# A change to a kernel

A Trainium2 kernel in raw Bass. Each change is traced through the code before it is run; then its result is given, and at the end why.

## The inputs

From the reference program:

~~~python
kernel_name = 'mk_adaln_d1_jaxref_r8_4c14a4'
~~~

The reference program's inputs, by name, type and shape:

~~~text
L0_attn_x: float32 [8, 256, 128]
L0_attn_w_down_q: float32 [64, 128]
L0_attn_w_down_kv: float32 [64, 128]
L0_attn_w_up_q: float32 [1024, 64]
L0_attn_w_up_k: float32 [1024, 64]
L0_attn_w_up_v: float32 [1024, 64]
L0_attn_w_out: float32 [128, 1024]
L0_attn_ln_scale: float32 [128]
L0_attn_ln_bias: float32 [128]
L0_ffn_gate_w: float32 [64, 128]
L0_ffn_gate_bias: float32 [64]
L0_ffn_eg_w: float32 [64, 64, 128]
L0_ffn_eu_w: float32 [64, 64, 128]
L0_ffn_ed_w: float32 [64, 128, 64]
L0_ffn_sg_w: float32 [128, 128]
L0_ffn_su_w: float32 [128, 128]
L0_ffn_sd_w: float32 [128, 128]
L0_c: float32 [8, 128]
L0_wmod: float32 [128, 768]
~~~

## The kernel

This version passes the check below. Parts that the changes do not touch are left out, as marked.

~~~python
from contextlib import ExitStack
from itertools import count
import numpy as np
import concourse.bass as bass
from concourse import mybir
F32 = mybir.dt.float32
F32R = mybir.dt.float32r
ALU = mybir.AluOpType
ACT = mybir.ActivationFunctionType
AX = mybir.AxisListType
ds = bass.ds
P = 128
B, SEQ, D = 8, 256, 128
T = B * SEQ
NT = T // P
CH = 512
NCH = T // CH
H, DH, DL = 16, 64, 64
NP = H // 2
E, INTER, K_EXP = 64, 64, 6
G, K_GRP = 8, 4
NPAIR = 1 + E // 2
WCOL = 512
WVAL = 384
LN_EPS = 1e-5
QK_SCALE = DH ** -0.5
TAKEN = -3e38
FILLER = -2e38
SWAP = [i ^ 1 for i in range(32)]
def bcast(ap, axis, n):
    return ap.unsqueeze(axis).to_broadcast([*ap.shape[:axis], n, *ap.shape[axis:]])
def wait(eng, sem, value):
    if isinstance(value, int) and value <= 0:
        return
    eng.wait_ge(sem, value)
def chunks(eng):
    yield 0
    with eng.Fori(1, NCH - 1) as c:
        yield c
    yield NCH - 1
def batches(eng):
    yield 0
    yield 1
    with eng.Fori(2, B - 1) as b:
        yield b
    yield B - 1
def steps(eng):
    for b in batches(eng):
        for j in range(NP):
            yield b * NP + j, b, j
def later(b, j, by):
    if j + by < 0:
        return None if isinstance(b, int) and b == 0 else (b - 1, j + by + NP)
    if j + by >= NP:
        return None if isinstance(b, int) and b == B - 1 else (b + 1, j + by - NP)
    return b, j + by
def behind(b, by):
    return not isinstance(b, int) or b >= by
def pairs(eng):
    yield 0, 0, 1
    yield 1, 1, 2
    with eng.Fori(1, (NPAIR - 1) // 2) as i:
        yield 2 * i, 0, i + 1
        yield 2 * i + 1, 1, i + 2
    yield NPAIR - 1, 0, None
def adaln_kernel(nc, io, out):
    ctx = ExitStack()
    with ctx:
        attn_mem, ahead_mem, moe_mem = ExitStack(), ExitStack(), ExitStack()
        def sb(name, shape, dt=F32, where=ctx):
            return where.enter_context(nc.sbuf_tensor(name, shape, dt))
        def sem(name):
            return ctx.enter_context(nc.semaphore(name))
        x_sb = sb("x_sb", [P, NT, D])
        mod = sb("mod", [P, B, 6, D])
        ident = sb("ident", [P, P])
        gate_w = sb("gate_w", [P, E])
        gate_b = sb("gate_b", [P, E])
# ... lines 79 to 88 left out
        minus_half = sb("minus_half", [P, 4])
        h2_hi = sb("h2_hi", [P, T], F32R)
        h2_lo = sb("h2_lo", [P, T], F32R)
        comb_s = sb("comb_s", [P, T], F32R)
        h2_now = sb("h2_now", [P, 2, D])
        h2t_now = sb("h2t_now", [P, SEQ])
        scores = sb("scores", [P, 2, E + 8])
        chosen = sb("chosen", [P, 2, E + 8])
        grp = sb("grp", [P, 2, 2 * G])
        grp_chosen = sb("grp_chosen", [P, 2, 2 * G])
        grp_top = sb("grp_top", [P, 2, 8])
        grp_mask = sb("grp_mask", [P, 2, G])
        exp_top = sb("exp_top", [P, 2, 8])
        comb = sb("comb", [P, 2, E])
        comb_sum = sb("comb_sum", [P, 2])
        comb_inv = sb("comb_inv", [P, 2])
        comb_2 = sb("comb_2", [P, 2, 2 * E])
        combt_now = sb("combt_now", [P, SEQ])
        with attn_mem:
            def asb(name, shape, dt=F32, where=attn_mem):
                return sb(name, shape, dt, where)
            cq = asb("cq", [P, T], F32R)
            ckv = asb("ckv", [P, T], F32R)
# ... lines 112 to 143 left out
            def msb(name, shape, dt=F32):
                return sb(name, shape, dt, moe_mem)
# ... lines 146 to 152 left out
        ps = ctx.enter_context(nc.psum_tensor("ps", [P, 8, CH], F32))
# ... lines 154 to 161 left out
        side_ps = ps[:, 6, SEQ:2 * SEQ]
        acc = [ps[:, 4 + i, :] for i in range(4)]
        def ring(u, c, r):
            return ps[:, (3 * c + r) % 4, :]
# ... lines 166 to 205 left out
        def _(sp):
            sp.dma_start(c_t[:, :], io["c_t"]).then_inc(in_s["c_t"], 16)
            sp.dma_start(w_mod[:, :], io["w_mod"]).then_inc(in_s["w_mod"], 16)
            xv = io["x"].rearrange("(c t p) d -> c p t d", c=NCH, p=P)
            for c in range(NCH):
                sp.dma_start(x_sb[:, 4 * c:4 * c + 4, :], xv[c]).then_inc(in_x[c], 16)
            for name, tile in (("ident", ident), ("ln_col", ln_col), ("w_down", w_down), ("w_up", w_up),
                               ("rope", rope), ("wv_diag", wv_diag), ("wo_t", wo_t),
                               ("gate_w", gate_w)):
                t = tile[(slice(None),) * len(tile.shape)]
                sp.dma_start(t, io[name]).then_inc(in_s[name], 16)
            sp.dma_start(gate_b[:, :], io["gate_b"].to_broadcast([P, E])).then_inc(in_s["gate_b"], 16)
            for p, par, _ in pairs(sp):
                wait(sp, w_split, p - 1)
                sp.dma_start(w_raw[par][:, :], io["w_pairs"][ds(p, 1)].rearrange("o p n -> (o p) n")
                             ).then_inc(in_w[par], 16)
            ov = out.rearrange("(c t p) d -> c p t d", c=NCH, p=P)
            for c in range(NCH):
                sp.wait_ge(y_ready, c + 1)
                sp.dma_start(ov[c], y[c % 2][:, :, :]).then_inc(stored, 16)
                sp.wait_ge(stored, 16 * (c + 1))
        @block.tensor
        def _(pe):
            pe.wait_ge(c_spread, 1)
            pe.wait_ge(in_s["w_mod"], 16)
            for b in range(B):
                mm = pe.matmul(ps[:, b // 2, (b % 2) * 2 * D:(b % 2 + 1) * 2 * D], c_rep[:, b, :],
                               w_mod[:, 0:2 * D], start=True, stop=True)
                if b % 2:
                    mm.then_inc(mod_mm, 1)
            def other_rows(batches):
                for b in batches:
                    if b >= 6:
                        pe.wait_ge(mod_copied, b + 1)
                    pe.matmul(rows_ps[b], c_rep[:, b, :], w_mod[:, 2 * D:6 * D], start=True,
                              stop=True).then_inc(mod_mm, 1)
            other_rows(range(4))
            pe.wait_ge(in_s["ident"], 16)
            pe.wait_ge(in_s["w_down"], 16)
            pe.wait_ge(mod_copied, B // 2)
            def project(n, b, j):
                wait(pe, swap_ready, n - 1)
                for half, lat in ((0, cq), (1, ckv)):
                    for w in (w_up_hi, w_up_lo):
                        mm = pe.matmul(up_ps[j % 2][:, half * SEQ:(half + 1) * SEQ],
                                       w[:, half, j * P:(j + 1) * P], lat[:, ds(b * SEQ, SEQ)],
                                       start=(w is w_up_hi), stop=(w is w_up_lo))
                mm.then_inc(up_mm, 1)
            for c in chunks(pe):
                pe.wait_ge(hn_ready, 4 * c + 4)
                for k in range(4):
                    mm = pe.transpose(hT_ps[:, k * P:(k + 1) * P], hn[:, k, :], ident[:, :])
                mm.then_inc(hT_mm, 1)
                if isinstance(c, int) and c == NCH - 1:
                    pe.wait_ge(w_up_split, 4)
# ... lines 261 to 270 left out
                for k in range(4):
                    mm = pe.matmul(tok_ps[:, k * DL:(k + 1) * DL], hT[:, k * P:(k + 1) * P],
                                   w_down[:, 1, 0:DL], start=True, stop=True)
                mm.then_inc(lat_mm, 1)
                if isinstance(c, int) and c == 0:
                    other_rows(range(4, B))
                if isinstance(c, int) and c == NCH - 1:
# ... lines 278 to 280 left out
                    for j in range(NP):
                        mm = pe.matmul(ps[:, 6 + j // 4, (j % 4) * D:(j % 4 + 1) * D],
                                       wv_diag[:, j, :], wo_t[:, j, :], start=True, stop=True)
                    mm.then_inc(wvo_mm, 1)
            pe.wait_ge(cq_ready, NCH)
            pe.wait_ge(ckv_ready, NCH)
            pe.wait_ge(ckvt_ready, NCH)
            def score(n, b, j):
                pe.wait_ge(qk_ready, n + 1)
                for h in range(2):
                    wait(pe, exp_done, 4 * n - 2 + 2 * h)
                    r = slice(DH * h, DH * (h + 1))
                    for qh in range(2):
                        mm = pe.matmul(s_ps[:, 2 * h + qh, :], qk[j % 4][r, qh * P:(qh + 1) * P],
                                       qk[j % 4][r, SEQ:2 * SEQ], start=True, stop=True)
                    mm.then_inc(s_mm, 1)
            def turn(n, b, j):
                for h in range(2):
                    pe.wait_ge((probs0_ready, probs1_ready)[h], 2 * n + 2 if h == 0 else n + 1)
                    wait(pe, (t0_copied, t1_copied)[h], n)
                    for kh in range(2):
                        for qh in range(2):
                            at = kh * SEQ + qh * P
                            mm = pe.transpose(t_ps[h][:, at:at + P],
                                              probs[j % 2][:, 2 * h + qh, kh * P:(kh + 1) * P], ident[:, :])
                    mm.then_inc(t_mm, 1)
            def mix(n, b, j):
                pe.wait_ge(t0_copied, n + 1)
                pe.wait_ge(t1_copied, n + 1)
                pe.wait_ge(kv_ready, b + 1)
                wait(pe, mix_ready, n)
                for kh in range(2):
                    for h in range(2):
                        mm = pe.matmul(o_ps[DL * h:DL * (h + 1), 0:SEQ], kv_now[:, kh, :],
                                       probs_t[j % 2][:, h, kh * SEQ:(kh + 1) * SEQ],
                                       start=(kh == 0), stop=(kh == 1))
                mm.then_inc(pv_mm, 1)
            def finish(n, b, j):
                pe.wait_ge(mix_ready, n + 1)
                if isinstance(b, int) and b == 0 and j == 0:
                    pe.wait_ge(wvo_ready, 1)
                if j == 0:
                    wait(pe, fin_copied, b)
                for qh in range(2):
                    mm = pe.matmul(f_ps[:, qh * D:(qh + 1) * D], mix_t[j % 2][:, qh * P:(qh + 1) * P],
                                   w_vo[:, j, :], start=(j == 0 and qh == 0), stop=(j == NP - 1),
                                   skip_group_check=True)
                mm.then_inc(fin_mm, 1)
            def h2_turn(b):
                pe.wait_ge(h2_ready, b + 1)
                for k in range(2):
                    mm = pe.transpose(side_ps[:, k * P:(k + 1) * P], h2_now[:, k, :], ident[:, :])
                mm.then_inc(h2t_mm, 1)
            def route(b):
                pe.wait_ge(h2t_ready, b + 1)
                for k in range(2):
                    mm = pe.matmul(side_ps[:, k * E:(k + 1) * E], h2t_now[:, k * P:(k + 1) * P],
                                   gate_w[:, :], start=True, stop=True)
                mm.then_inc(logit_mm, 1)
            def comb_turn(b, to):
                pe.wait_ge(comb2_ready, b + 1)
                for k in range(2):
                    mm = pe.transpose(to[:, k * P:(k + 1) * P], comb_2[:, k, :], ident[:, :])
                mm.then_inc(combt_mm, 1)
            score(0, 0, 0)
            pe.wait_ge(in_s["gate_w"], 16)
            for n, b, j in steps(pe):
                side = None
                if j == 0 and behind(b, 2):
# ... lines 350 to 352 left out
                elif j == 6 and behind(b, 2):
                    pe.wait_ge(mix_ready, n - 1)
                    comb_turn(b - 2, side_ps)
                    side = (combt_ready, b - 1)
                elif j == 7 and behind(b, 1):
                    pe.wait_ge(mix_ready, n - 1)
                    h2_turn(b - 1)
                    side = (h2t_ready, b)
                for stage, by in ((score, 1), (mix, -1), (finish, -2), (project, 3), (turn, 0)):
                    at = later(b, j, by)
                    if stage is mix and side:
# ... lines 364 to 369 left out
            route(B - 2)
            def product(bank, w, par, cols, c, first=True, last=True):
                for a, x, k in ((w_hi, h2_hi, 0), (w_hi, h2_lo, 1), (w_lo, h2_hi, 2)):
                    mm = pe.matmul(bank, a[par][:, cols], x[:, c * CH:(c + 1) * CH],
                                   start=(k == 0), stop=(k == 2))
                return mm
            def down(u, c, par, first, last):
                pe.wait_ge(hlo_ready, u + 1)
                wcols = slice(256, 384)
                for a, x, k in ((w_hi, h_hi, 0), (w_hi, h_lo, 1), (w_lo, h_hi, 2)):
                    mm = pe.matmul(acc[c], a[par][:, wcols], x[c][:, :], start=(first and k == 0),
                                   stop=(last and k == 2), skip_group_check=True)
                mm.then_inc(down_mm, 1)
            pe.wait_ge(ones_ready, 2)
            for p, par, _ in pairs(pe):
                shared = isinstance(p, int) and p == 0
                pe.wait_ge(w_split, p + 1)
                for c in range(NCH):
                    u = p * NCH + c
                    wait(pe, he_ready, u - 1)
                    if shared:
                        pe.wait_ge(h2lo_ready, 2 * c + 2)
                    product(ring(u, c, 0), None, par, slice(0, 128), c).then_inc(gate_mm, 1)
                    if shared and c == 2:
                        pe.wait_ge(exp_ready, B - 1)
                        h2_turn(B - 1)
                    if shared and c == 3:
                        route(B - 1)
                    wait(pe, silu_ready, u)
                    product(ring(u, c, 1), None, par, slice(128, 256), c).then_inc(upx_mm, 1)
                    wait(pe, hu_ready, u)
                    if isinstance(p, int) and p == 1:
                        pe.wait_ge(combs_ready, 2 * c + 2)
                    right = ones[:, :] if shared else comb_s[:, c * CH:(c + 1) * CH]
                    pe.matmul(ring(u, c, 2), w_hi[par][:, 384:512], right, start=True,
                              stop=True).then_inc(sel_mm, 1)
                    if shared and c < 2:
                        continue
                    if isinstance(p, int) and p == 1 and c < 2:
                        if c == 1:
                            pe.wait_ge(combt_ready, B - 1)
                        comb_turn(B - 2 + c, ps[:, 7, c * SEQ:(c + 1) * SEQ])
                        if c == 0:
                            pe.wait_ge(exp_ready, B)
                        else:
                            pe.wait_ge(combt_ready, B)
                    if shared and c == 2:
# ... lines 417 to 419 left out
            U = NPAIR * NCH
            down(U - 2, 2, 0, False, True)
            down(U - 1, 3, 0, False, True)
            for c in range(NCH):
                pe.wait_ge(yt_ready, c + 1)
                for k in range(4):
                    mm = pe.transpose(ps[:, c, k * P:(k + 1) * P], y_t[c % 2][:, k * P:(k + 1) * P],
                                      ident[:, :])
                mm.then_inc(y_mm, 1)
        @block.vector
        def _(dve):
            word = count()
            def wait_by_memset(sem, value):
                dve.wait_ge(sem, value)
                at = next(word) % P
                dve.memset(unused[:, at:at + 1], 0.0)
            def layernorm_stats(src, k0, st, ag, rs, done, tiles=4):
                for k in range(tiles):
                    dve.bn_stats(stats[:, k0 + k, :], src(k)).then_inc(st, 1)
                wait_by_memset(st, tiles * done + tiles)
                for k in range(tiles):
                    dve.bn_aggr(mv[:, k0 + k, :], stats[:, k0 + k, :]).then_inc(ag, 1)
                dve.wait_ge(ag, tiles * done + tiles)
                dve.tensor_scalar(var_eps[:, k0:k0 + tiles], mv[:, k0:k0 + tiles, 1], LN_EPS, None,
                                  ALU.add).then_inc(rs[0], 1)
            def normalise(dst, src, k0, rs, done, ready, tiles=4):
                dve.wait_ge(rs[1], done + 1)
                for k in range(tiles):
                    dve.tensor_scalar(dst(k), src(k), mv[:, k0 + k, 0:1], rstd[:, k0 + k:k0 + k + 1],
                                      ALU.subtract, ALU.mult).then_inc(ready, 1)
# ... lines 450 to 452 left out
            def one_more(batches, row, copied):
                dve.wait_ge(mod_copied, copied)
                dve.tensor_scalar(mod[:, batches, row, :], mod[:, batches, row, :], 1.0, None, ALU.add
                                  ).then_inc(mod_one, 1)
            def latent_low(c):
                for bank, lat, hi, ready in ((0, cq, cq_hi, cq_ready), (1, ckv, ckv_hi, ckv_ready)):
                    dve.wait_ge(hi, c + 1)
                    dve.tensor_tensor(lat[DL:P, ds(c * CH, CH)], lat_ps[bank][DL:P, :],
                                      lat[DL:P, ds(c * CH, CH)], ALU.subtract).then_inc(ready, 1)
            def x_tile(c, k):
                return x_sb[:, ds(c * 4 + k, 1), :]
            def h0_tile(c, k):
                return h0[:, ds(c * 4 + k, 1), :]
            def stats_a(c):
                layernorm_stats(lambda k: x_tile(c, k), 0, st_a, ag_a, rs_a, c)
            def rotate(n, b, j):
                dve.wait_ge(up_mm, n + 1)
                wait(dve, qk_ready, n - 1)
                dve.tensor_tensor(scaled[j % 2][:, :].rearrange("p (a t) -> p a t", a=2),
                                  up_ps[j % 2].rearrange("p (a t) -> p a t", a=2),
                                  bcast(rope[:, 0, :], 1, 2), ALU.mult).then_inc(scaled_ready, 1)
                dve.stream_shuffle(swapped[j % 2][:, :], up_ps[j % 2], SWAP).then_inc(swap_ready, 1)
# ... lines 475 to 506 left out
            def gates(j):
# ... lines 508 to 518 left out
                else:
                    dve.wait_ge(size_ready, i + 1)
                    dve.scalar_tensor_tensor(gate, gate_size[:, :, :], 0.5, gate_sign[:, :, :],
                                             ALU.max, ALU.mult).then_inc(gate_ready, 1)
                    dve.wait_ge(gate_ready, i + 1)
            def maximum(n, b, j):
                for h in range(2):
                    rows = slice(2 * h, 2 * h + 2)
                    dve.wait_ge(s_mm, 2 * n + h + 1)
                    dve.tensor_reduce(row_max[j % 2][:, rows], s_ps[:, rows, :], AX.X, ALU.max
                                      ).then_inc(max_ready, 1)
                    dve.wait_ge(max_ready, 2 * n + h + 1)
                    dve.tensor_scalar(neg_max[j % 2][:, rows], row_max[j % 2][:, rows], -QK_SCALE, None,
                                      ALU.mult).then_inc(neg_ready, 1)
            def invert(n, b, j):
                dve.wait_ge(exp_done, 4 * n + 4)
                dve.reciprocal(inv_sum[j % 2][:, :], row_sum[j % 2][:, :]).then_inc(inv_ready, 1)
                dve.wait_ge(inv_ready, n + 1)
                for i in range(2):
                    dve.tensor_scalar(probs[j % 2][:, i, :], probs[j % 2][:, i, :],
                                      inv_sum[j % 2][:, i:i + 1], None, ALU.mult).then_inc(probs0_ready, 1)
            def output(b):
                dve.wait_ge(fin_mm, NP * b + NP)
                dve.wait_ge(x2_ready, b + 1)
                dve.tensor_tensor(att_y[:, :, :], f_ps.rearrange("p (t d) -> p t d", t=2),
                                  h0[:, ds(b * 2, 2), :], ALU.add).then_inc(fin_copied, 1)
            def h2_stats(b):
                wait_by_memset(x2_ready, b + 2)
                layernorm_stats(lambda k: x_sb[:, ds(2 * b + k, 1), :], 8, st_c, ag_c, rs_c, b, 2)
            def h2_scale(b):
                wait(dve, h2t_mm, b)
                normalise(lambda k: h2_now[:, k:k + 1, :], lambda k: x_sb[:, ds(2 * b + k, 1), :],
                          8, rs_c, b, nm_c, 2)
            def h2_shift(b):
                dve.wait_ge(nm_c, 2 * b + 2)
                dve.tensor_tensor(h2_now[:, :, :], h2_now[:, :, :],
                                  mod[:, ds(b, 1), 4, :].to_broadcast([P, 2, D]), ALU.mult
                                  ).then_inc(ml_c, 1)
                dve.wait_ge(ml_c, b + 1)
                dve.tensor_tensor(h2_now[:, :, :], h2_now[:, :, :],
                                  mod[:, ds(b, 1), 3, :].to_broadcast([P, 2, D]), ALU.add
                                  ).then_inc(h2_ready, 1)
            sc = scores[:, :, 0:E]
            by_group = sc.rearrange("p t (g e) -> p t g e", g=G)
            def group_scores(b):
                dve.wait_ge(exp_ready, b + 1)
                dve.tensor_scalar(sc, sc, 1.0, None, ALU.add).then_inc(plus_ready, 1)
                dve.wait_ge(plus_ready, b + 1)
                dve.reciprocal(sc, sc).then_inc(sig_ready, 1)
                dve.wait_ge(sig_ready, b + 1)
                dve.tensor_tensor(sc, sc, bcast(gate_b[:, :], 1, 2), ALU.add).then_inc(sc_ready, 1)
                dve.wait_ge(sc_ready, b + 1)
                dve.tensor_reduce(grp[:, :, 0:G], by_group, AX.X, ALU.max).then_inc(gm_ready, 1)
            def take(picked, top, of, n, keep, found, cleared, taken, b):
                for k in range(2):
                    dve.max(top[:, k, :], of[:, k, 0:n]).then_inc(found, 1)
                dve.wait_ge(found, 2 * b + 2)
                dve.memset(top[:, :, keep:8], FILLER).then_inc(cleared, 1)
                wait_by_memset(cleared, b + 1)
                for k in range(2):
                    dve.match_replace(picked[:, k, :], top[:, k, :], of[:, k, :], TAKEN
                                      ).then_inc(taken, 1)
            def choose_groups(b):
                wait_by_memset(gm_ready, b + 1)
                take(grp_chosen, grp_top, grp, G, K_GRP, gtop, gtop_set, gpick, b)
            def mask_groups(b):
                dve.wait_ge(gpick, 2 * b + 2)
                dve.tensor_scalar(grp_mask[:, :, :], grp_chosen[:, :, 0:G], TAKEN, None, ALU.is_equal
                                  ).then_inc(gmask_ready, 1)
                dve.wait_ge(gmask_ready, b + 1)
                dve.tensor_tensor(by_group, by_group,
                                  grp_mask[:, :, :].unsqueeze(3).to_broadcast([P, 2, G, E // G]),
                                  ALU.mult).then_inc(masked_ready, 1)
            def choose_experts(b):
                wait_by_memset(masked_ready, b + 1)
                take(chosen, exp_top, scores, E, K_EXP, etop, etop_set, epick, b)
            def weights_sum(b):
                dve.wait_ge(epick, 2 * b + 2)
                dve.scalar_tensor_tensor(comb[:, :, :], chosen[:, :, 0:E], TAKEN, sc, ALU.is_equal,
                                         ALU.mult).then_inc(comb_ready, 1)
                dve.wait_ge(comb_ready, b + 1)
                dve.tensor_reduce(comb_sum[:, :], comb[:, :, :], AX.X, ALU.add).then_inc(csum_ready, 1)
                dve.wait_ge(csum_ready, b + 1)
                dve.tensor_scalar(comb_sum[:, :], comb_sum[:, :], 1e-8, None, ALU.add).then_inc(ceps, 1)
                dve.wait_ge(ceps, b + 1)
                dve.reciprocal(comb_inv[:, :], comb_sum[:, :]).then_inc(cinv, 1)
            def expert_weights(b):
                dve.wait_ge(cinv, b + 1)
                wait(dve, combt_mm, b)
                for half in range(2):
                    ins = dve.tensor_tensor(comb_2[:, :, half * E:(half + 1) * E], comb[:, :, :],
                                            comb_inv[:, :].unsqueeze(2).to_broadcast([P, 2, E]),
                                            ALU.mult)
                ins.then_inc(comb2_ready, 1)
            def comb_low(b):
                dve.wait_ge(comb_hi, b + 1)
                cs = comb_s[E:P, ds(b * SEQ, SEQ)]
                dve.tensor_tensor(cs, combt_now[E:P, :], cs, ALU.subtract).then_inc(combs_ready, 1)
            maximum(0, 0, 0)
            invert(0, 0, 0)
            dve.wait_ge(in_s["gate_b"], 16)
            dve.wait_ge(filler_ready, 3)
            for n, b, j in steps(dve):
                if later(b, j, 1):
                    maximum(n + 1, *later(b, j, 1))
                if isinstance(b, int) and b == 0:
                    if j < 6:
                        gates(j)
                    elif j == 6:
                        one_more(slice(0, B), 4, B // 2 + B)
                        dve.wait_ge(mod_one, 3)
                    else:
                        dve.wait_ge(in_w[0], 16)
                        dve.tensor_copy(w_hi[0][:, :], w_raw[0][:, :]).then_inc(w_rounded, 1)
                for stage, when, by in ((group_scores, 0, 2), (choose_groups, 1, 2),
                                        (mask_groups, 2, 2), (choose_experts, 3, 2),
                                        (weights_sum, 4, 2), (expert_weights, 5, 2),
                                        (h2_shift, 6, 1), (comb_low, 7, 2)):
                    if j == when and behind(b, by):
                        stage(b - by)
                for stage, by in ((rotate, 3), (invert, 1)):
                    if later(b, j, by):
                        stage(n + by, *later(b, j, by))
                for stage, when, by in ((output, 1, 1), (h2_stats, 3, 1), (h2_scale, 5, 1)):
                    if j == when and behind(b, by):
                        stage(b - by)
            output(B - 1)
            group_scores(B - 2)
            choose_groups(B - 2)
            h2_stats(B - 1)
            def round_weights(par, value):
                dve.wait_ge(in_w[par], value)
                dve.tensor_copy(w_hi[par][:, :], w_raw[par][:, :]).then_inc(w_rounded, 1)
            for p, par, loads in pairs(dve):
                for c in range(NCH):
                    u = p * NCH + c
                    if c == 2 and loads is not None:
                        wait(dve, down_mm, NCH * p)
                        round_weights(1 - par, 16 * loads)
                    dve.wait_ge(upx_mm, u + 1)
                    dve.wait_ge(silu_ready, u + 1)
                    dve.tensor_tensor(h_u[c][:, :], ring(u, c, 1), silu_g[c][:, :], ALU.mult
                                      ).then_inc(hu_ready, 1)
                    for stage, when, b in ((group_scores, 4, 7), (choose_experts, 5, 7),
                                           (comb_low, 6, 7)):
                        if isinstance(u, int) and u == when:
                            stage(b)
                    dve.wait_ge(sel_mm, u + 1)
                    dve.wait_ge(hu_ready, u + 1)
                    wait(dve, hlo_ready, u - 3)
                    dve.tensor_tensor(h_e[c][:, :], ring(u, c, 2), h_u[c][:, :], ALU.mult
                                      ).then_inc(he_ready, 1)
                    for stage, when, b in ((h2_scale, 0, 7), (h2_shift, 0, 7), (mask_groups, 1, 6),
                                           (choose_experts, 2, 6), (weights_sum, 2, 6),
                                           (expert_weights, 3, 6),
                                           (choose_groups, 4, 7), (mask_groups, 4, 7),
                                           (weights_sum, 5, 7), (expert_weights, 5, 7),
                                           (comb_low, 5, 6)):
                        if isinstance(u, int) and u == when:
                            stage(b)
            for c in range(NCH):
                dve.wait_ge(y_mm, c + 1)
                wait(dve, stored, 16 * (c - 1))
# ... lines 682 to 689 left out
        def _(act):
# ... lines 691 to 696 left out
            def other_rows(batches):
                for b in batches:
                    act.wait_ge(mod_mm, B // 2 + b + 1)
                    act.copy(mod[:, b, 2:6, :].rearrange("p a d -> p (a d)"), rows_ps[b]
                             ).then_inc(mod_copied, 1)
# ... lines 702 to 721 left out
            def exponent(n, b, j):
                wait(act, t_mm, 2 * (n - 1))
                wait(act, inv_ready, n - 1)
                for i in range(4):
                    if i % 2 == 0:
                        act.wait_ge(neg_ready, 2 * n + i // 2 + 1)
                    act.activation(probs[j % 2][:, i, :], s_ps[:, i, :], ACT.Exp,
                                   bias=neg_max[j % 2][:, i:i + 1], scale=QK_SCALE,
                                   accum_out=row_sum[j % 2][:, i:i + 1]).then_inc(exp_done, 1)
            def copy_turned(n, b, j):
                wait(act, pv_mm, n - 1)
                for h in range(2):
                    act.wait_ge(t_mm, 2 * n + 1 + h)
                    act.copy(probs_t[j % 2][:, h, :], t_ps[h]).then_inc((t0_copied, t1_copied)[h], 1)
            def copy_mix(n, b, j):
                act.wait_ge(pv_mm, n + 1)
                wait(act, fin_mm, n - 1)
                act.copy(mix_t[j % 2][:, :], o_ps[:, 0:SEQ]).then_inc(mix_ready, 1)
            def copy_h2t(b):
                act.wait_ge(h2t_mm, b + 1)
                wait(act, logit_mm, b)
                wait(act, h2lo_ready, b)
                act.copy(h2t_now[:, :], side_ps).then_inc(h2t_ready, 1)
            def h2_high(b):
                act.wait_ge(h2t_ready, b + 1)
                act.copy(h2_hi[:, ds(b * SEQ, SEQ)], h2t_now[:, :]).then_inc(h2hi_ready, 1)
            def logit_exp(b):
                act.wait_ge(logit_mm, b + 1)
                wait(act, comb2_ready, b)
                act.activation(scores[:, :, 0:E], side_ps[:, 0:2 * E].rearrange("p (t e) -> p t e", e=E),
                               ACT.Exp, scale=-1.0).then_inc(exp_ready, 1)
            def latents_now(n, b):
                wait(act, pv_mm, n)
                act.copy(kv_now[:, :, :], ckv_tok[:, ds(b * 2, 2), :]).then_inc(kv_ready, 1)
            def copy_combt(b, of):
                act.wait_ge(combt_mm, b + 1)
                wait(act, combs_ready, b)
                act.copy(combt_now[:, :], of).then_inc(combt_ready, 1)
            def comb_high(b):
                act.wait_ge(combt_ready, b + 1)
                act.copy(comb_s[:, ds(b * SEQ, SEQ)], combt_now[:, :]).then_inc(comb_hi, 1)
            exponent(0, 0, 0)
            for n, b, j in steps(act):
                if j == 0 and behind(b, 2):
                    logit_exp(b - 2)
                elif j == 6 and behind(b, 2):
                    copy_combt(b - 2, side_ps)
                elif j == 7 and behind(b, 1):
                    copy_h2t(b - 1)
# ... lines 771 to 783 left out
            def silu(u, c):
                act.wait_ge(gate_mm, u + 1)
                wait(act, hu_ready, u - 3)
                act.activation(silu_g[c][:, :], ring(u, c, 0), ACT.Silu).then_inc(silu_ready, 1)
            def split_high(u, c):
                act.wait_ge(he_ready, u + 1)
                wait(act, down_mm, u - 3)
                act.copy(h_hi[c][:, :], h_e[c][:, :]).then_inc(hhi_ready, 1)
            for p, par, _ in pairs(act):
                first = isinstance(p, int) and p == 0
                for c in range(NCH):
                    u = p * NCH + c
                    silu(u, c)
                    if isinstance(u, int) and u == 2:
                        copy_h2t(B - 1)
                        h2_high(B - 1)
                    if isinstance(u, int) and u == 3:
                        logit_exp(B - 1)
                    if isinstance(u, int) and u == 5:
                        for k in range(2):
                            copy_combt(B - 2 + k, ps[:, 7, k * SEQ:(k + 1) * SEQ])
                            comb_high(B - 2 + k)
                    if not (first and c == 0):
                        split_high(u - 1, (c - 1) % 4)
            split_high(NPAIR * NCH - 1, 3)
            for c in range(NCH):
                act.wait_ge(down_mm, (NPAIR - 1) * NCH + c + 1)
                wait(act, y_mm, c - 1)
                act.copy(y_t[c % 2][:, :], acc[c]).then_inc(yt_ready, 1)
        @block.gpsimd
        def _(pool):
            pool.memset(minus_half[:, :], -0.5).then_inc(half_ready, 1)
            pool.memset(unused_pool[:, :], 0.0).then_inc(x2_ready, 1)
            pool.memset(scores[:, :, E:E + 8], FILLER).then_inc(filler_ready, 1)
            pool.memset(grp[:, :, G:2 * G], FILLER).then_inc(filler_ready, 1)
            pool.memset(combt_now[:, :], 1.0).then_inc(filler_ready, 1)
            pool.wait_ge(filler_ready, 3)
            for k in range(2):
                pool.tensor_copy(ones[:, k * SEQ:(k + 1) * SEQ], combt_now[:, :]).then_inc(ones_ready, 1)
            pool.wait_ge(half_ready, 1)
            def inverse_root(rs, k0, done, tiles=4):
                pool.wait_ge(rs[0], done + 1)
                at = slice(k0, k0 + tiles)
                pool.tensor_tensor(rstd[:, at], var_eps[:, at], minus_half[:, 0:tiles], ALU.pow
                                   ).then_inc(rs[1], 1)
            def up_low(piece):
                at = (slice(None), piece // 2, slice((piece % 2) * CH, (piece % 2 + 1) * CH))
                pool.tensor_tensor(w_up_lo[at], w_up[at], w_up_hi[at], ALU.subtract
                                   ).then_inc(w_up_split, 1)
            def rotate(n, b, j):
                pool.wait_ge(swap_ready, n + 1)
                sw = swapped[j % 2][:, :].rearrange("p (a t) -> p a t", a=2)
                pool.tensor_tensor(sw, sw, bcast(rope[:, 1, :], 1, 2), ALU.mult).then_inc(sin_done, 1)
                pool.wait_ge(scaled_ready, n + 1)
                pool.wait_ge(sin_done, n + 1)
                wait(pool, s_mm, 2 * (n - 3))
                pool.tensor_tensor(qk[j % 4][:, :], scaled[j % 2][:, :], swapped[j % 2][:, :], ALU.add
                                   ).then_inc(qk_ready, 1)
# ... lines 842 to 853 left out
            def normalise(n, b, j):
                pool.wait_ge(inv_ready, n + 1)
                pool.tensor_tensor(probs[j % 2][:, 2:4, :], probs[j % 2][:, 2:4, :],
                                   inv_sum[j % 2][:, 2:4].unsqueeze(2).to_broadcast([P, 2, SEQ]), ALU.mult
                                   ).then_inc(probs1_ready, 1)
            def residual(b):
                pool.wait_ge(gate_ready, 1)
                pool.wait_ge(fin_copied, b + 1)
                pool.tensor_tensor(att_y[:, :, :], att_y[:, :, :],
                                   mod[:, ds(b, 1), 2, :].to_broadcast([P, 2, D]), ALU.mult
                                   ).then_inc(gated, 1)
                pool.wait_ge(gated, b + 1)
                pool.tensor_tensor(x_sb[:, ds(b * 2, 2), :], att_y[:, :, :], x_sb[:, ds(b * 2, 2), :],
                                   ALU.add).then_inc(x2_ready, 1)
            def h2_low(b):
                pool.wait_ge(h2hi_ready, b + 1)
                cols = ds(b * SEQ, SEQ)
                pool.tensor_tensor(h2_lo[:, cols], h2t_now[:, :], h2_hi[:, cols], ALU.subtract
                                   ).then_inc(h2lo_ready, 1)
            def weights_low(p, par):
                pool.wait_ge(w_rounded, p + 1)
                pool.tensor_tensor(w_lo[par][:, 0:WVAL], w_raw[par][:, 0:WVAL], w_hi[par][:, 0:WVAL],
                                   ALU.subtract).then_inc(w_split, 1)
# ... lines 877 to 892 left out
            inverse_root(rs_c, 8, B - 1, 2)
            def split_low(u, c):
                pool.wait_ge(hhi_ready, u + 1)
                wait(pool, down_mm, u - 3)
                pool.tensor_tensor(h_lo[c][:, :], h_e[c][:, :], h_hi[c][:, :], ALU.subtract
                                   ).then_inc(hlo_ready, 1)
            for p, par, loads in pairs(pool):
                for c in range(NCH):
                    if isinstance(p, int) and p == 0 and c == 2:
                        h2_low(B - 1)
                    split_low(p * NCH + c, c)
                    if c == 1 and loads is not None:
                        weights_low(p + 1, 1 - par)
def rope_tables():
    inv = 1.0 / 10000.0 ** (np.arange(0, DH, 2, dtype=np.float32) / DH)
    f = np.outer(np.arange(SEQ, dtype=np.float32), inv)
    cos = np.concatenate([np.cos(f), np.cos(f)], -1)[:, ::2]
    sin = np.concatenate([np.sin(f), np.sin(f)], -1)[:, ::2]
    feat = np.arange(P) % DH
    sign = np.where(feat % 2 == 0, -1.0, 1.0).astype(np.float32)
    return np.stack([cos[:, feat // 2].T, sin[:, feat // 2].T * sign[:, None]], 1).astype(np.float32)
def kernel(**inputs):
    import concourse.bacc as bacc
# ... lines 916 to 951 left out
    for name, v in f.items():
        v = np.ascontiguousarray(v)
        arrays["in_" + name] = v
        io[name] = nc.dram_tensor("in_" + name, v.shape, F32, kind="ExternalInput").ap()
    out = nc.dram_tensor("out_0", (T, D), F32, kind="ExternalOutput").ap()
# ... lines 957 to 960 left out
~~~

## The check

Each version is built for the chip and then run in the instruction-level simulator with its race detector on. The run must end, and the outputs must be finite and agree with the reference within bounds. A version can fail by a data race, a semaphore race, a deadlock, NaN or inf, wrong values, a read of memory that it has not written, or a refusal by the build. The simulator fills memory that was never written with NaN and refuses most reads of bytes that still belong to an earlier tile. The race detector takes semaphore waits and drains, with what follows from them, as order. Queue order serves between TensorE's matmuls and transposes, except in the row-tile case below; on another engine it does not order a compute instruction's write after an earlier compute instruction's read, whatever the distance. It also counts as data races, when nothing orders them, two engines on one PSUM bank and 32-partition quadrant, reads included; two matmuls from different row tiles of one tiling mode into one bank and quadrant; and two Pool instructions in which different Q7 cores both read or both write the same 16 partitions, the cores being counted from each operand's start partition. A wait on an engine's compute instruction covers its earlier compute instructions. Most reads of SBUF or PSUM bytes last written under another tensor's name are refused, padding included.

## Change 1, to the kernel above

~~~diff
--- before.py
+++ after.py
@@ -56,6 +56,8 @@
     return b, j + by
 def behind(b, by):
     return not isinstance(b, int) or b >= by
+def last(b):
+    return 1 if isinstance(b, int) and b == B - 1 else 0
 def pairs(eng):
     yield 0, 0, 1
     yield 1, 1, 2
@@ -92,7 +94,7 @@
         comb_s = sb("comb_s", [P, T], F32R)
         h2_now = sb("h2_now", [P, 2, D])
         h2t_now = sb("h2t_now", [P, SEQ])
-        scores = sb("scores", [P, 2, E + 8])
+        scores_of = [sb(f"scores{i}", [P, 2, E + 8]) for i in range(2)]
         chosen = sb("chosen", [P, 2, E + 8])
         grp = sb("grp", [P, 2, 2 * G])
         grp_chosen = sb("grp_chosen", [P, 2, 2 * G])
@@ -102,7 +104,7 @@
         comb = sb("comb", [P, 2, E])
         comb_sum = sb("comb_sum", [P, 2])
         comb_inv = sb("comb_inv", [P, 2])
-        comb_2 = sb("comb_2", [P, 2, 2 * E])
+        comb_of = [sb(f"comb_of{i}", [P, 2, 2 * E]) for i in range(2)]
         combt_now = sb("combt_now", [P, SEQ])
         with attn_mem:
             def asb(name, shape, dt=F32, where=attn_mem):
@@ -340,7 +342,7 @@
             def comb_turn(b, to):
                 pe.wait_ge(comb2_ready, b + 1)
                 for k in range(2):
-                    mm = pe.transpose(to[:, k * P:(k + 1) * P], comb_2[:, k, :], ident[:, :])
+                    mm = pe.transpose(to[:, k * P:(k + 1) * P], comb_of[last(b)][:, k, :], ident[:, :])
                 mm.then_inc(combt_mm, 1)
             score(0, 0, 0)
             pe.wait_ge(in_s["gate_w"], 16)
@@ -390,10 +392,10 @@
                     if shared:
                         pe.wait_ge(h2lo_ready, 2 * c + 2)
                     product(ring(u, c, 0), None, par, slice(0, 128), c).then_inc(gate_mm, 1)
-                    if shared and c == 2:
+                    if shared and c == 1:
                         pe.wait_ge(exp_ready, B - 1)
                         h2_turn(B - 1)
-                    if shared and c == 3:
+                    if shared and c == 2:
                         route(B - 1)
                     wait(pe, silu_ready, u)
                     product(ring(u, c, 1), None, par, slice(128, 256), c).then_inc(upx_mm, 1)
@@ -558,9 +560,12 @@
                 dve.tensor_tensor(h2_now[:, :, :], h2_now[:, :, :],
                                   mod[:, ds(b, 1), 3, :].to_broadcast([P, 2, D]), ALU.add
                                   ).then_inc(h2_ready, 1)
-            sc = scores[:, :, 0:E]
-            by_group = sc.rearrange("p t (g e) -> p t g e", g=G)
+            def all_scores(b):
+                return scores_of[last(b)][:, :, 0:E]
+            def by_group(b):
+                return all_scores(b).rearrange("p t (g e) -> p t g e", g=G)
             def group_scores(b):
+                sc = all_scores(b)
                 dve.wait_ge(exp_ready, b + 1)
                 dve.tensor_scalar(sc, sc, 1.0, None, ALU.add).then_inc(plus_ready, 1)
                 dve.wait_ge(plus_ready, b + 1)
@@ -568,7 +573,7 @@
                 dve.wait_ge(sig_ready, b + 1)
                 dve.tensor_tensor(sc, sc, bcast(gate_b[:, :], 1, 2), ALU.add).then_inc(sc_ready, 1)
                 dve.wait_ge(sc_ready, b + 1)
-                dve.tensor_reduce(grp[:, :, 0:G], by_group, AX.X, ALU.max).then_inc(gm_ready, 1)
+                dve.tensor_reduce(grp[:, :, 0:G], by_group(b), AX.X, ALU.max).then_inc(gm_ready, 1)
             def take(picked, top, of, n, keep, found, cleared, taken, b):
                 for k in range(2):
                     dve.max(top[:, k, :], of[:, k, 0:n]).then_inc(found, 1)
@@ -586,15 +591,15 @@
                 dve.tensor_scalar(grp_mask[:, :, :], grp_chosen[:, :, 0:G], TAKEN, None, ALU.is_equal
                                   ).then_inc(gmask_ready, 1)
                 dve.wait_ge(gmask_ready, b + 1)
-                dve.tensor_tensor(by_group, by_group,
+                dve.tensor_tensor(by_group(b), by_group(b),
                                   grp_mask[:, :, :].unsqueeze(3).to_broadcast([P, 2, G, E // G]),
                                   ALU.mult).then_inc(masked_ready, 1)
             def choose_experts(b):
                 wait_by_memset(masked_ready, b + 1)
-                take(chosen, exp_top, scores, E, K_EXP, etop, etop_set, epick, b)
+                take(chosen, exp_top, scores_of[last(b)], E, K_EXP, etop, etop_set, epick, b)
             def weights_sum(b):
                 dve.wait_ge(epick, 2 * b + 2)
-                dve.scalar_tensor_tensor(comb[:, :, :], chosen[:, :, 0:E], TAKEN, sc, ALU.is_equal,
+                dve.scalar_tensor_tensor(comb[:, :, :], chosen[:, :, 0:E], TAKEN, all_scores(b), ALU.is_equal,
                                          ALU.mult).then_inc(comb_ready, 1)
                 dve.wait_ge(comb_ready, b + 1)
                 dve.tensor_reduce(comb_sum[:, :], comb[:, :, :], AX.X, ALU.add).then_inc(csum_ready, 1)
@@ -604,9 +609,10 @@
                 dve.reciprocal(comb_inv[:, :], comb_sum[:, :]).then_inc(cinv, 1)
             def expert_weights(b):
                 dve.wait_ge(cinv, b + 1)
-                wait(dve, combt_mm, b)
+                if not last(b):
+                    wait(dve, combt_mm, b)
                 for half in range(2):
-                    ins = dve.tensor_tensor(comb_2[:, :, half * E:(half + 1) * E], comb[:, :, :],
+                    ins = dve.tensor_tensor(comb_of[last(b)][:, :, half * E:(half + 1) * E], comb[:, :, :],
                                             comb_inv[:, :].unsqueeze(2).to_broadcast([P, 2, E]),
                                             ALU.mult)
                 ins.then_inc(comb2_ready, 1)
@@ -617,7 +623,7 @@
             maximum(0, 0, 0)
             invert(0, 0, 0)
             dve.wait_ge(in_s["gate_b"], 16)
-            dve.wait_ge(filler_ready, 3)
+            dve.wait_ge(filler_ready, 4)
             for n, b, j in steps(dve):
                 if later(b, j, 1):
                     maximum(n + 1, *later(b, j, 1))
@@ -644,7 +650,6 @@
                         stage(b - by)
             output(B - 1)
             group_scores(B - 2)
-            choose_groups(B - 2)
             h2_stats(B - 1)
             def round_weights(par, value):
                 dve.wait_ge(in_w[par], value)
@@ -659,7 +664,7 @@
                     dve.wait_ge(silu_ready, u + 1)
                     dve.tensor_tensor(h_u[c][:, :], ring(u, c, 1), silu_g[c][:, :], ALU.mult
                                       ).then_inc(hu_ready, 1)
-                    for stage, when, b in ((group_scores, 4, 7), (choose_experts, 5, 7),
+                    for stage, when, b in ((weights_sum, 5, 7), (expert_weights, 5, 7),
                                            (comb_low, 6, 7)):
                         if isinstance(u, int) and u == when:
                             stage(b)
@@ -668,11 +673,11 @@
                     wait(dve, hlo_ready, u - 3)
                     dve.tensor_tensor(h_e[c][:, :], ring(u, c, 2), h_u[c][:, :], ALU.mult
                                       ).then_inc(he_ready, 1)
-                    for stage, when, b in ((h2_scale, 0, 7), (h2_shift, 0, 7), (mask_groups, 1, 6),
-                                           (choose_experts, 2, 6), (weights_sum, 2, 6),
-                                           (expert_weights, 3, 6),
-                                           (choose_groups, 4, 7), (mask_groups, 4, 7),
-                                           (weights_sum, 5, 7), (expert_weights, 5, 7),
+                    for stage, when, b in ((h2_scale, 0, 7), (h2_shift, 0, 7), (choose_groups, 1, 6),
+                                           (mask_groups, 1, 6), (choose_experts, 2, 6),
+                                           (group_scores, 2, 7), (weights_sum, 3, 6),
+                                           (expert_weights, 3, 6), (choose_groups, 3, 7),
+                                           (mask_groups, 4, 7), (choose_experts, 4, 7),
                                            (comb_low, 5, 6)):
                         if isinstance(u, int) and u == when:
                             stage(b)
@@ -747,8 +752,9 @@
                 act.copy(h2_hi[:, ds(b * SEQ, SEQ)], h2t_now[:, :]).then_inc(h2hi_ready, 1)
             def logit_exp(b):
                 act.wait_ge(logit_mm, b + 1)
-                wait(act, comb2_ready, b)
-                act.activation(scores[:, :, 0:E], side_ps[:, 0:2 * E].rearrange("p (t e) -> p t e", e=E),
+                if not last(b):
+                    wait(act, comb2_ready, b)
+                act.activation(scores_of[last(b)][:, :, 0:E], side_ps[:, 0:2 * E].rearrange("p (t e) -> p t e", e=E),
                                ACT.Exp, scale=-1.0).then_inc(exp_ready, 1)
             def latents_now(n, b):
                 wait(act, pv_mm, n)
@@ -794,10 +800,10 @@
                 for c in range(NCH):
                     u = p * NCH + c
                     silu(u, c)
-                    if isinstance(u, int) and u == 2:
+                    if isinstance(u, int) and u == 1:
                         copy_h2t(B - 1)
                         h2_high(B - 1)
-                    if isinstance(u, int) and u == 3:
+                    if isinstance(u, int) and u == 2:
                         logit_exp(B - 1)
                     if isinstance(u, int) and u == 5:
                         for k in range(2):
@@ -814,10 +820,11 @@
         def _(pool):
             pool.memset(minus_half[:, :], -0.5).then_inc(half_ready, 1)
             pool.memset(unused_pool[:, :], 0.0).then_inc(x2_ready, 1)
-            pool.memset(scores[:, :, E:E + 8], FILLER).then_inc(filler_ready, 1)
+            for i in range(2):
+                pool.memset(scores_of[i][:, :, E:E + 8], FILLER).then_inc(filler_ready, 1)
             pool.memset(grp[:, :, G:2 * G], FILLER).then_inc(filler_ready, 1)
             pool.memset(combt_now[:, :], 1.0).then_inc(filler_ready, 1)
-            pool.wait_ge(filler_ready, 3)
+            pool.wait_ge(filler_ready, 4)
             for k in range(2):
                 pool.tensor_copy(ones[:, k * SEQ:(k + 1) * SEQ], combt_now[:, :]).then_inc(ones_ready, 1)
             pool.wait_ge(half_ready, 1)
@@ -900,9 +907,9 @@
                 for c in range(NCH):
                     if isinstance(p, int) and p == 0 and c == 2:
                         h2_low(B - 1)
-                    split_low(p * NCH + c, c)
                     if c == 1 and loads is not None:
                         weights_low(p + 1, 1 - par)
+                    split_low(p * NCH + c, c)
 def rope_tables():
     inv = 1.0 / 10000.0 ** (np.arange(0, DH, 2, dtype=np.float32) / DH)
     f = np.outer(np.arange(SEQ, dtype=np.float32), inv)
~~~

### Trace

**Step 1. Hunks in order.**
- `last(b)`: 1 for the Python integer 7, otherwise 0.
- `scores` becomes `scores_of[0..1]`, [128, 2, 72] fp32; `comb_2` becomes `comb_of[0..1]`, [128, 2, 128] fp32.
- PE `comb_turn` reads `comb_of[last(b)]`.
- PE `h2_turn(7)` moves from c=2 to c=1 and `route(7)` from c=3 to c=2 (bank 6, columns 256:512).
- DVE score stages index by batch; `expert_weights(7)` loses its `combt_mm` wait.
- `filler_ready` target goes from 3 to 4 on DVE and Pool.
- DVE `choose_groups(6)` leaves the pre-loop; batch 6 and 7 stages are redistributed over u=1..5.
- ACT `logit_exp(7)` loses its `comb2_ready` wait; `copy_h2t(7)`/`h2_high(7)` move to u=1, `logit_exp(7)` to u=2.
- Pool fills two score tails; `weights_low` now precedes `split_low` at c=1.

**Step 2. Names and indices.** Does a register batch choose buffer 1? `isinstance(b, int)` fails for it, so it takes 0. In the unrolled tail of `steps`, b=7 calls stages with 5 or 6, also 0. Only an explicit 7 gives 1. `product` and `down` have a parameter called `last`, but neither calls the function. At p=1, `comb_turn(B - 2 + c, ...)` reads buffer 0 for batch 6 and buffer 1 for batch 7, matching `expert_weights`.

**Step 3. First reads of the new bytes.** `match_replace` reads all 72 columns of `scores_of[1]`. Columns 64:72 come from the Pool memset; increments are 2 + 1 + 1 = 4, and DVE waits 4 before any stage. Columns 0:64 come from `logit_exp(7)`, awaited through `exp_ready` 8. Both halves of `comb_of[1]` are written before `comb2_ready` 8, on which `comb_turn(7)` waits. Shapes and operand memories are as before. Growth is 576 + 1024 = 1600 bytes per partition; the total cannot be formed from the printed allocations.

**Step 4. PE and ACT at u=0..3: is there a cycle?** PE c=0 issues gate, upx and sel, so DVE finishes `h_e(0)` and runs `h2_scale(7)`, `h2_shift(7)`, giving `h2_ready` 8. PE c=1 posts `gate_mm` 2 and then waits `exp_ready` 7 and `h2_ready` 8. The former is `logit_exp(6)`; its call is in omitted ACT code, and the printed expert loop has no such call. ACT `silu(1)` needs only `gate_mm` 2, then `copy_h2t(7)` needs `h2t_mm` 8, `logit_mm` 7 from `route(B - 2)`, and `h2lo_ready` 7. Pool's printed expert loop has only `h2_low(B - 1)`, so batch 6 lies in the omitted earlier part.
PE c=2 waits `h2t_ready` 8 in `route(7)`; ACT supplies it at u=1 before `split_high(0)`. ACT u=2 runs `silu(2)` on `gate_mm` 3, posted before `route(7)`, and `logit_exp(7)` on `logit_mm` 8. DVE's `group_scores(7)` at u=2 comes after `h_e(2)`, so it does not block PE's c=2 work. PE c=3 needs `h2lo_ready` 8, which Pool reaches after `split_low(1)`. No cycle so far; lines 417–419 are not shown.

**Step 5. Bank 6.** Can PE write while another engine reads? `h2_turn(7)` follows `exp_ready` 7, so the old logits have been read; `h2_ready` 8 also follows DVE's final `output` through `x2_ready`. `route(7)` follows `h2t_ready` 8, after ACT's copy. The next printed write there is `acc[2]` at u=4: p=1, c=0 has `pe.wait_ge(exp_ready, B)`, after ACT's logit read. The Trainium skill's PSUM page makes two engines in one bank and quadrant a collision; these waits separate them.
`h2t_now` is overwritten after `logit_mm` 7 and `h2lo_ready` 7; the latter also covers ACT's own `h2_high(6)` read because Pool waited on `h2hi_ready`.

**Step 6. Pool reorder.** At pair p, `weights_low(p+1)` waits `w_rounded` p+2, from DVE at c=2. DVE first waits `down_mm` 4p. Does that need the now-delayed `split_low(4p+1)`? PE produces `down_mm` 4p at c=1 with `down(4p-1)`, needing `hlo_ready` 4p, from the previous pair. DVE's `h_e(4p+1)` needs only `hlo_ready` 4p-2. At p=0, both thresholds vanish. At p=1, DVE needs `down_mm` 4 and `hlo_ready` 2, both available. In a middle pair p=10 it needs 40 and 38. The last pair has `loads` None. After rounding, Pool resumes, and PE's c=3 `down(4p+1)` proceeds. Old `w_lo[1-par]` readers are finished at `down_mm` 4p, so the write is ordered too.

**Step 7. DVE stage order and shared scratch.** Batch 6 chooses and masks groups at u=1; u=2 chooses its experts, then scores batch 7. The `grp` write for 7 follows `gpick` 14, awaited in `mask_groups(6)`. At u=3, `choose_groups(7)` overwrites `grp_top` after `gpick` 14 and `grp_chosen` after `gmask_ready` 7. At u=4, `grp_mask` is rewritten after `masked_ready` 7, awaited in `choose_experts(6)`. `exp_top` is rewritten after `epick` 14 and `chosen` after `comb_ready` 7, both awaited at u=3. The in-place multiply on `scores_of[1]` follows `gm_ready` 8. The same waits order data against the writes, which matters because the skill's Vector page says DRAIN does not make a same-engine read-after-write safe.

**Step 8. The removed `comb2_ready` wait.** Formerly `logit_exp(7)` waited `comb2_ready` 7, and DVE's `exp_ready` 8 thus ordered `weights_sum(7)` behind the reads of `comb` and `comb_inv` in `expert_weights(6)`. Is that edge lost? `weights_sum(7)` is now at u=5 in the first list, after `dve.wait_ge(upx_mm, u + 1)`, value 6. PE's upx for u=5 comes after `comb_turn(6)` at u=4, which executed `pe.wait_ge(comb2_ready, b + 1)`, value 7. The increment sits on the second half's multiply, covering the first. The write to `comb` is therefore ordered after both reads; `comb_inv` follows by the same edge. `comb_sum` is covered by `cinv` 7.

**Step 9. The other removed wait and u=4..7 progress.** `expert_weights(7)` writes a buffer with no earlier reader, so `combt_mm` is not needed. PE u=4 waits `comb2_ready` 7, produced at DVE u=3. PE u=5 posts `upx_mm` 6 and `sel_mm` 6, then waits `combt_ready` 7; ACT's `silu(5)` already has `gate_mm` 6, and its copy needs `combs_ready` 6 from the attention loop. `comb_turn(7)` gets `comb2_ready` 8 from DVE before `h_e(5)`. ACT's second copy needs `combs_ready` 7 from `comb_low(6)` after `h_e(5)`, whose `sel_mm` 6 is posted. PE then gets `combt_ready` 8. At u=7, `combs_ready` 8 comes from `comb_low(7)` at DVE u=6. Bank 7's second transpose follows the first copy, and `acc[3]` follows the second.

**Step 10. Weighing.** No fault has been found. The riskiest access is the batch 7 overwrite of `comb`, closed by `dve.wait_ge(upx_mm, u + 1)` at u=5 through PE's `comb2_ready` wait. Residual doubt lies in the unseen lines and space total. The forecast is a pass.

Verdict before the run: it passes the check (chance of passing: 87 in 100).

### Result

The version passed the check.

## Why change 1 passed

A near version deadlocked:

~~~text
DeadlockException: Deadlock detected!
simulate(): machine quiescent with 38 timeline(s) still parked — deadlock:
  core 0 I-1518: parked on SemWait { wait: SyncWait { sync_type: semaphore, id: 182, ant_name: Some("h2lo_ready"), wait_mode: sem_ge_imm, wait_value: Some(8), wait_reg: None }, receive_overhead_ns: 29 }
  core 0 I-3051: parked on SemWait { wait: SyncWait { sync_type: semaphore, id: 185, ant_name: Some("exp_ready"), wait_mode: sem_ge_imm, wait_value: Some(8), wait_reg: None }, receive_overhead_ns: 7 }
[cut]
~~~

From that version to this one (the hunks that bear on the fault; 7 others are left out):

~~~diff
--- before.py
+++ after.py
@@ -57,4 +57,6 @@
 def behind(b, by):
     return not isinstance(b, int) or b >= by
+def last(b):
+    return 1 if isinstance(b, int) and b == B - 1 else 0
 def pairs(eng):
     yield 0, 0, 1
@@ -93,5 +95,5 @@
         h2_now = sb("h2_now", [P, 2, D])
         h2t_now = sb("h2t_now", [P, SEQ])
-        scores = sb("scores", [P, 2, E + 8])
+        scores_of = [sb(f"scores{i}", [P, 2, E + 8]) for i in range(2)]
         chosen = sb("chosen", [P, 2, E + 8])
         grp = sb("grp", [P, 2, 2 * G])
@@ -559,7 +561,10 @@
                                   mod[:, ds(b, 1), 3, :].to_broadcast([P, 2, D]), ALU.add
                                   ).then_inc(h2_ready, 1)
-            sc = scores[:, :, 0:E]
-            by_group = sc.rearrange("p t (g e) -> p t g e", g=G)
+            def all_scores(b):
+                return scores_of[last(b)][:, :, 0:E]
+            def by_group(b):
+                return all_scores(b).rearrange("p t (g e) -> p t g e", g=G)
             def group_scores(b):
+                sc = all_scores(b)
                 dve.wait_ge(exp_ready, b + 1)
                 dve.tensor_scalar(sc, sc, 1.0, None, ALU.add).then_inc(plus_ready, 1)
@@ -747,6 +753,7 @@
             def logit_exp(b):
                 act.wait_ge(logit_mm, b + 1)
-                wait(act, comb2_ready, b)
-                act.activation(scores[:, :, 0:E], side_ps[:, 0:2 * E].rearrange("p (t e) -> p t e", e=E),
+                if not last(b):
+                    wait(act, comb2_ready, b)
+                act.activation(scores_of[last(b)][:, :, 0:E], side_ps[:, 0:2 * E].rearrange("p (t e) -> p t e", e=E),
                                ACT.Exp, scale=-1.0).then_inc(exp_ready, 1)
             def latents_now(n, b):
~~~

It could most easily have broken in the batch 7 routing that now runs at units 1 to 4. DVE issues `(group_scores, 2, 7)` at u=2, but `(expert_weights, 3, 6)` only at u=3. `group_scores(7)` waits `exp_ready` 8, which only ACT's `logit_exp(7)` gives.

In the near version that call still ran `wait(act, comb2_ready, b)`, value 7, which comes from `expert_weights(6)`, behind `group_scores(7)` on DVE. ACT waits on DVE and DVE on ACT. The rest follows: `split_high(1)` stands behind `logit_exp(7)` on ACT, so Pool's `split_low(1)` never ends, `h2_low(7)` is not reached, and PE at c=3 stays on `h2lo_ready` 8. The message prints both values, `exp_ready` 8 and `h2lo_ready` 8; that I-3051 is DVE's wait and I-1518 PE's is likely, as no engine is named.

Here `if not last(b):` skips the wait, and `scores_of[last(b)]` makes that sound: batch 7 writes buffer 1, which no earlier batch reads. The kernel before the change kept the wait safely because `logit_exp(7)` ran at u=3 and `group_scores` for 7 at u=4, behind `expert_weights(6)`. The rule comes from the code: an in-order queue cannot pass a wait that its own later instruction must satisfy.

On a chip. No chip run of this version is shown, and a pass in the simulator leaves that open.

The trace in hindsight. The forecast was right. Step 4 decided it: `logit_exp(7)` needs `logit_mm` 8 and nothing from DVE's u=3. Step 8 asked only which data order the removed `comb2_ready` wait had given, not that keeping it would close a cycle; its replacement edge through `upx_mm` 6 recounts correctly.

Step 5 has false words: "The next printed write there is `acc[2]` at u=4". No call that writes `acc[2]` at u=4 is printed; the printed one is `down(U - 2, 2, 0, False, True)`, and the earlier `down` calls stand among left-out lines. Step 6 likewise rested on left-out calls for `down(4p-1)` and `down(4p+1)`, and step 4 for the place of `logit_exp(6)`. The pass settles the doubt about space; those about unseen lines it settles for the simulator only.

To carry over. When a stage is moved earlier on one queue, check whether its producer on another engine still waits for a semaphore that the first queue raises only after that stage. If a second buffer is what lets the wait go, check that the last batch really writes and reads that buffer throughout.
